# Reworked setup of the per-channel and per-batch constants: parameter loads, condition sum, and first-trip ordering on the vector engine

A Trainium2 kernel in raw Bass, reviewed for correctness before it was run.

## The reference

~~~python
import numpy as np
import jax
import jax.numpy as jnp
def _softmax(x, axis=-1):
    return jax.nn.softmax(x, axis=axis)
def _gelu(x):
    return jax.nn.gelu(x, approximate=True)
def _silu(x):
    return jax.nn.silu(x)
def _sigmoid(x):
    return jax.nn.sigmoid(x)
def _layernorm(x, axis=-1, eps=1e-05):
    m = jnp.mean(x, axis=axis, keepdims=True)
    v = jnp.var(x, axis=axis, keepdims=True)
    return (x - m) / jnp.sqrt(v + eps)
def _scatter_add(tgt, idx, src, axis=0):
    return tgt.at[idx].add(src)
def _segment_sum(src, seg, n):
    return jax.ops.segment_sum(src, seg, n)
kernel_name = 'mk_adaln_ffn_d1_seqx_r2_a36507'
def setup_inputs(seed: int=0):
    np.random.seed(seed)
    _w = jnp.asarray
    def _rec_inputs():
        import jax
        import jax.numpy as jnp
        _rk = jax.random.key(seed)
        x = -0.000125 + 0.9999 * jax.random.normal(jax.random.fold_in(_rk, 1), (4, 1024, 1024), jnp.float32)
        _lenS = 1024 - jax.random.randint(jax.random.fold_in(_rk, 7), (4,), 0, max(1, 1024 // 4) + 1, jnp.int32)
        _lenS2 = 1024 - jax.random.randint(jax.random.fold_in(_rk, 8), (4,), 0, max(1, 1024 // 4) + 1, jnp.int32)
        fside_BxSxS_0 = -1.52775e-05 + 0.999936 * jax.random.normal(jax.random.fold_in(_rk, 11), (4, 1024, 1024), jnp.float32)
        cond_512 = -5.03954e-05 + 1.00559 * jax.random.normal(jax.random.fold_in(_rk, 12), (4, 256), jnp.float32)
        return (x, fside_BxSxS_0, cond_512)
    x, fside_BxSxS_0, cond_512 = _rec_inputs()
    def _L0_cond_setup():
        import jax, jax.numpy as jnp
        from jax import lax
        import numpy as np
        B, T, C, TD = (8, 1024, 1024, 256)
        def _bi_wkv(r, k, v, w, u, time_emb):
            tf = jax.nn.sigmoid(jnp.sum(time_emb, axis=-1))[:, None, None]
            decay = jnp.exp(-jnp.exp(w.astype(jnp.float32)))[None, :] * (0.5 + 0.5 * tf[:, :, 0])
            kf = k.astype(jnp.float32)
            vf = v.astype(jnp.float32)
            ek = jnp.exp(jnp.minimum(kf, 30.0))
            ekv = ek * vf
            def step(carry, x):
                a, b = carry
                ekv_t, ek_t = x
                a = a * decay + ekv_t
                b = b * decay + ek_t
                return ((a, b), (a, b))
            ekv_t = jnp.swapaxes(ekv, 0, 1)
            ek_t = jnp.swapaxes(ek, 0, 1)
            init = (jnp.zeros_like(decay), jnp.zeros_like(decay))
            _, (nf, df) = lax.scan(step, init, (ekv_t, ek_t))
            _, (nb, db) = lax.scan(step, init, (ekv_t, ek_t), reverse=True)
            nf = jnp.swapaxes(nf, 0, 1)
            df = jnp.swapaxes(df, 0, 1)
            nb = jnp.swapaxes(nb, 0, 1)
            db = jnp.swapaxes(db, 0, 1)
            euk = jnp.exp(jnp.minimum(u.astype(jnp.float32)[None, None, :] + kf, 30.0))
            num = nf + nb - ekv + euk * vf
            den = df + db - ek + euk
            base = jax.nn.sigmoid(r.astype(jnp.float32)) * (num / jnp.maximum(den, 1e-08))
            out = base * (0.8 + 0.2 * tf)
            return out.astype(r.dtype)
        key = jax.random.key(seed)
        ks = jax.random.split(key, 6)
        return {'r': jax.random.normal(ks[0], (B, T, C), dtype=jnp.float32), 'k': jax.random.normal(ks[1], (B, T, C), dtype=jnp.float32), 'v': jax.random.normal(ks[2], (B, T, C), dtype=jnp.float32), 'w': jax.random.normal(ks[3], (C,), dtype=jnp.float32), 'u': jax.random.normal(ks[4], (C,), dtype=jnp.float32), 'time_emb': jax.random.normal(ks[5], (B, TD), dtype=jnp.float32)}
    _L0_cond_all = _L0_cond_setup()
    _L0_cond_in = {k: v for k, v in _L0_cond_all.items() if k in ('w', 'u')}
    del _L0_cond_all
    def _L0_ffn_setup():
        import jax, jax.numpy as jnp
        import numpy as np
        def binarize_weight(w):
            alpha = jnp.mean(jnp.abs(w), axis=tuple(range(1, w.ndim)), keepdims=True)
            bw = jnp.where(w >= 0, 1.0, -1.0) * alpha
            return jax.lax.stop_gradient(bw - w) + w
        key = jax.random.key(seed)
        k1, k2, k3 = jax.random.split(key, 3)
        in_features, out_features = (1024, 1024)
        x = jax.random.normal(k1, (8, 1024, in_features), dtype=jnp.float32)
        std = np.sqrt(2.0 / out_features).astype(np.float32)
        weight = jax.random.normal(k2, (out_features, in_features), dtype=jnp.float32) * std
        bias = jax.random.normal(k3, (out_features,), dtype=jnp.float32) * 0.01
        return {'x': x, 'weight': weight, 'bias': bias}
    _L0_ffn_all = _L0_ffn_setup()
    _L0_ffn_in = {k: v for k, v in _L0_ffn_all.items() if k in ('weight', 'bias')}
    del _L0_ffn_all
    return {'x': x, 'fside_BxSxS_0': fside_BxSxS_0, 'cond_512': cond_512, 'L0_cond_w': _L0_cond_in['w'], 'L0_cond_u': _L0_cond_in['u'], 'L0_ffn_weight': _L0_ffn_in['weight'], 'L0_ffn_bias': _L0_ffn_in['bias']}
def reference(x, fside_BxSxS_0, cond_512, L0_cond_w, L0_cond_u, L0_ffn_weight, L0_ffn_bias):
    import jax
    import jax.numpy as jnp
    def _L0_cond_ref(r, k, v, w, u, time_emb):
        import jax, jax.numpy as jnp
        from jax import lax
        import numpy as np
        B, T, C, TD = (8, 1024, 1024, 256)
        def _bi_wkv(r, k, v, w, u, time_emb):
            tf = jax.nn.sigmoid(jnp.sum(time_emb, axis=-1))[:, None, None]
            decay = jnp.exp(-jnp.exp(w.astype(jnp.float32)))[None, :] * (0.5 + 0.5 * tf[:, :, 0])
            kf = k.astype(jnp.float32)
            vf = v.astype(jnp.float32)
            ek = jnp.exp(jnp.minimum(kf, 30.0))
            ekv = ek * vf
            def step(carry, x):
                a, b = carry
                ekv_t, ek_t = x
                a = a * decay + ekv_t
                b = b * decay + ek_t
                return ((a, b), (a, b))
            ekv_t = jnp.swapaxes(ekv, 0, 1)
            ek_t = jnp.swapaxes(ek, 0, 1)
            init = (jnp.zeros_like(decay), jnp.zeros_like(decay))
            _, (nf, df) = lax.scan(step, init, (ekv_t, ek_t))
            _, (nb, db) = lax.scan(step, init, (ekv_t, ek_t), reverse=True)
            nf = jnp.swapaxes(nf, 0, 1)
            df = jnp.swapaxes(df, 0, 1)
            nb = jnp.swapaxes(nb, 0, 1)
            db = jnp.swapaxes(db, 0, 1)
            euk = jnp.exp(jnp.minimum(u.astype(jnp.float32)[None, None, :] + kf, 30.0))
            num = nf + nb - ekv + euk * vf
            den = df + db - ek + euk
            base = jax.nn.sigmoid(r.astype(jnp.float32)) * (num / jnp.maximum(den, 1e-08))
            out = base * (0.8 + 0.2 * tf)
            return out.astype(r.dtype)
        return _bi_wkv(r, k, v, w, u, time_emb)
    def _L0_ffn_ref(x, weight, bias):
        import jax, jax.numpy as jnp
        import numpy as np
        def binarize_weight(w):
            alpha = jnp.mean(jnp.abs(w), axis=tuple(range(1, w.ndim)), keepdims=True)
            bw = jnp.where(w >= 0, 1.0, -1.0) * alpha
            return jax.lax.stop_gradient(bw - w) + w
        bw = binarize_weight(weight)
        return jnp.einsum('bsi,oi->bso', x, bw) + bias
    x = x + _L0_ffn_ref(_L0_cond_ref(x, fside_BxSxS_0, fside_BxSxS_0, L0_cond_w, L0_cond_u, cond_512), L0_ffn_weight, L0_ffn_bias)
    return x
_drawn_inputs = setup_inputs
def setup_inputs(seed=0):
    import zlib
    import numpy as np
    out = dict(_drawn_inputs(seed))
    spreads = {}
    factors = {'L0_ffn_bias': 6.25}
    for name, (base, spread) in spreads.items():
        noise = np.random.default_rng([zlib.crc32(name.encode()), seed]).standard_normal(out[name].shape)
        drawn = base * np.exp(spread * noise) if base else spread * noise
        out[name] = jnp.asarray(drawn.astype(out[name].dtype))
    for name, factor in factors.items():
        out[name] = (out[name] * factor).astype(out[name].dtype)
    return out
~~~

## The kernel before

This version passed the check below.

~~~python
from contextlib import ExitStack
import concourse.bass as bass
from concourse import mybir
from concourse.alu_op_type import AluOpType as ALU
P = 128
F32 = mybir.dt.float32
F16 = mybir.dt.float16
BF16 = mybir.dt.bfloat16
ACT = mybir.ActivationFunctionType
AX = mybir.AxisListType
E30 = 10686474581524.463
DEN_MIN = 1e-8
LN_BIAS = 2.0 ** -60
S_MIN = 2.0 ** -40
HI_SCALE = 2.0 ** -4
LO_GAIN = 2.0 ** 14
SIGN = 0.5
SEED = 2
def bi_wkv_binary_ffn(nc, x, k, cond, w, u, weight, bias, out):
    B, T, C = x.shape
    CT = C // P
    TT = T // P
    H = 512
    NH = T // H
    TH = H // P
    N = B * CT
    LAG = CT + 1
    TD = cond.shape[1]
    NPART = 4
    NE = N - NPART
    PARTS, WHOLE = 1, 2
    assert T == C and NH == 2 and CT == 2 * NPART and NPART % 2 == 0
    def tile_of(a, n):
        return a.rearrange("b (q p) (c f) -> b c p q f", p=P, f=P)[n // CT, n % CT]
    with ExitStack() as ctx:
        def sb(name, shape, dt=F32):
            return ctx.enter_context(nc.sbuf_tensor(name, shape, dt))
        def ps(name, shape, dt=F32):
            return ctx.enter_context(nc.psum_tensor(name, shape, dt))
        def sem(name):
            return ctx.enter_context(nc.semaphore(name))
        k_nat = [sb(f"k_nat{p}", [P, TT, P]) for p in range(2)]
        x_nat = [sb(f"x_nat{p}", [P, TT, P]) for p in range(2)]
        pair = [sb(f"pair{p}", [P, 2, T]) for p in range(2)]
        ek = [a[:, 0, :] for a in pair]
        ekv = [a[:, 1, :] for a in pair]
        euk = [sb(f"euk{p}", [P, T]) for p in range(2)]
        own = [sb(f"own{p}", [P, T]) for p in range(2)]
        rec = [sb(f"rec{p}", [P, T]) for p in range(2)]
        wkv = [sb(f"wkv{p}", [P, T]) for p in range(2)]
        y_fm = [sb(f"y_fm{p}", [P, T]) for p in range(2)]
        x_res = [sb(f"x_res{p}", [P, TT, P]) for p in range(2)]
        o_nat = [sb(f"o_nat{p}", [P, TT, P]) for p in range(2)]
        y_part = sb("y_part", [P, NPART, T])
        y_start = sb("y_start", [P, 2])
        acts = sb("acts", [P, 2, 2 * CT, T], F16)
        sgn = sb("sgn", [P, CT, C], F16)
        w_nat = y_fm
        junk = x_res[0][:, :, :].rearrange("p q f -> p (q f)")
        s_nat = [o_nat[p][:, 0:TT // 2, :].rearrange("p q f -> p (q f)").bitcast(F16) for p in range(2)]
        ident = sb("ident", [P, P])
        ident16 = sb("ident16", [P, P], F16)
        rows = sb("rows", [3 * CT, P])
        wub = sb("wub", [P, 3 * CT])
        condb = sb("condb", [P, B, TD])
        csum = sb("csum", [P, B])
        ecs = sb("ecs", [P, B])
        tf1 = sb("tf1", [P, B])
        tf = sb("tf", [P, B])
        half = sb("half", [P, B])
        gain = sb("gain", [P, B])
        ew = sb("ew", [P, CT])
        eew = sb("eew", [P, CT])
        dec = sb("dec", [P, N])
        onem = sb("onem", [P, N])
        scl = sb("scl", [P, N])
        back = sb("back", [P, N])
        ucol = sb("ucol", [P, N])
        bcol = sb("bcol", [P, N])
        asum = sb("asum", [P, CT])
        oscale = sb("oscale", [P, N])
        lnb = sb("lnb", [P, 1])
        two = sb("two", [P, 1])
        kT = ps("kT", [P, T])
        sT = ps("sT", [P, T])
        prod = ps("prod", [P, NH, H])
        yT = ps("yT", [P, TH, P])
        cols_ps = ps("cols_ps", [P, 2, N])
        dec_ps, back_ps = cols_ps[:, 0, :], cols_ps[:, 1, :]
        wT = prod[:, 0, :].bitcast(F16).rearrange("p (c f) -> p c f", c=CT)
        wub_ps = yT[:, :, :].rearrange("p q f -> p (q f)")[:, 0:3 * CT]
        s_par, s_cond, s_id, s_rows, s_dve, s_act, s_osc = (
            sem(a) for a in ("s_par", "s_cond", "s_id", "s_rows", "s_dve", "s_act", "s_osc"))
        k_in, x_in, r_in, w_in, o_out, num_in, res_in = (
            [sem(f"{a}{p}") for p in range(2)]
            for a in ("k_in", "x_in", "r_in", "w_in", "o_out", "num_in", "res_in"))
        st = {a: sem("d_" + a) for a in (
            "kT", "exps", "sig", "sT", "clamp", "val", "own", "Fd", "Fn", "starts", "yd", "yn", "den",
            "ln", "rec", "chk", "two", "inv", "gate", "base", "hi", "hib", "lo",
            "prod", "ev", "yT0", "yT1", "yc0", "yc1", "abs", "sgn", "wT", "wTc")}
        def seed(eng, *steps):
            for a in steps:
                eng.sem_inc(st[a], SEED)
        def done(eng, a, n):
            eng.wait_ge(st[a], n + 1 + SEED)
        def all_added(eng):
            last = N - LAG - 1
            eng.wait_ge(res_in[last % 2], last // 2 * 16 + 16)
            eng.wait_ge(res_in[(last - 1) % 2], (last - 1) // 2 * 16 + 16)
        def landed(eng, sems, n, p):
            eng.wait_ge(sems[p], (n - p) * 8 + 16)
        def over(eng, lo, hi, step):
            if eng is None:
                yield from range(lo, hi, step)
            else:
                with eng.Fori(lo, hi, step) as q:
                    yield q
        def flags(n):
            m = n - LAG
            return dict(wt=int(n < CT), early=int(n < N), nxt=int(n + 1 < N), nxt3=int(n + 3 < N),
                        mid=int(1 <= n <= N), low=int(2 <= n <= N + 1), out=int(0 <= m < N),
                        outl=int(1 <= m <= N), outs=int(2 <= m <= N - LAG + 1),
                        half=n - NE - 1 if NE < n <= N else None,
                        tail=0 if n <= N else PARTS if n <= N + NPART else WHOLE)
        def run(eng, step):
            n = 0
            for lo, hi in ((2, CT), (LAG + 3, NE), (N + 2, N + NPART), (N + 1 + NPART, N + LAG)):
                while n < lo:
                    step(n, n % 2, **flags(n))
                    n += 1
                assert all(flags(i) == flags(lo) for i in range(lo, hi)) and (hi - lo) % 2 == 0
                for q in over(eng, lo, hi - 1, 2):
                    step(q, lo % 2, **flags(lo))
                    step(q + 1, 1 - lo % 2, **flags(lo))
                n = hi
            while n <= N + LAG:
                step(n, n % 2, **flags(n))
                n += 1
        prods = [prod[:, :, :], kT[:, :].rearrange("p (h t) -> p h t", h=NH)]
        parts = [bank[:, :] for bank in (sT, sT, kT, sT)]
        yTs = [yT[:, :, :], sT[:, H:T].rearrange("p (q f) -> p q f", q=TH)]
        s_half, s_halfc = sem("s_half"), sem("s_halfc")
        block = ctx.enter_context(nc.Block())
        @block.sync
        def _(sp):
            for p in range(2):
                sp.sem_inc(o_out[p], 16)
            sp.dma_start(k_nat[0][:, :, :], tile_of(k, 0)).then_inc(k_in[0], 16)
            for i, a in enumerate((w, u, bias)):
                sp.dma_start(rows[i * CT:(i + 1) * CT, :], a.rearrange("(c p) -> c p", p=P)).then_inc(s_par, 16)
            sp.dma_start(condb[:, :, :].rearrange("p b d -> p (b d)"),
                         cond.rearrange("b d -> (b d)").partition_broadcast(P)).then_inc(s_cond, 16)
            sp.dma_start(k_nat[1][:, :, :], tile_of(k, 1)).then_inc(k_in[1], 16)
            for p in range(2):
                sp.dma_start(x_nat[p][:, :, :], tile_of(x, p)).then_inc(x_in[p], 16)
            def store(m, p):
                sp.dma_start(tile_of(out_, m), o_nat[p][:, :, :]).then_inc(o_out[p], 16)
            def step(n, p, wt, early, nxt, nxt3, mid, low, out, outl, outs, half, tail):
                m = n - LAG
                if wt:
                    done(sp, "sgn", n - 2)
                    done(sp, "abs", n - 2)
                    sp.dma_start(w_nat[p][:, :], weight.rearrange("(o p) i -> o p i", p=P)[n])\
                      .then_inc(w_in[p], 16)
                if early and not wt and not out:
                    done(sp, "abs", CT - 1)
                if outs:
                    landed(sp, res_in, m - 2, 1 - p)
                    store(m - 2, 1 - p)
                if out:
                    if tail:
                        done(sp, "yc1", m - 2)
                    sp.dma_start(x_res[1 - p][:, :, :], tile_of(x, m)).then_inc(r_in[1 - p], 16)
                if outl and tail:
                    done(sp, "yc0", m - 1)
                    done(sp, "yc1", m - 1)
                    store(m - 1, p)
            out_ = out
            run(None, step)
            for p in range(2):
                sp.wait_ge(o_out[p], 16 * N // 2 + 16)
        @block.gpsimd
        def _(pool):
            seed(pool, "chk", "inv", "base", "lo")
            pool.memset(ident[:, :], 1.0).then_inc(s_id, 1)
            pool.wait_ge(s_id, 1)
            pool.affine_select(out=ident[:, :], in_=ident[:, :], compare_op=ALU.is_equal, fill=0.0, base=0,
                               pattern=[[-1, P]], channel_multiplier=1).then_inc(s_id, 1)
            def step(n, p, wt, early, nxt, nxt3, mid, low, out, outl, outs, half, tail):
                W, R = wkv[1 - p][:, :], rec[1 - p][:, :]
                if mid:
                    done(pool, "yn", n - 1)
                    pool.dma_start(ekv[1 - p], own[1 - p][:, :], accum_op=ALU.add).then_inc(num_in[1 - p], 16)
                    done(pool, "rec", n - 1)
                    done(pool, "lo", n - 3)
                    pool.tensor_tensor(W, euk[1 - p][:, :], R, ALU.mult).then_inc(st["chk"], 1)
                if low:
                    done(pool, "hib", n - 2)
                    slot = (n - 2) % (2 * CT)
                    pool.tensor_tensor(acts[:, 1, slot, :], wkv[p][:, :], rec[p][:, :], ALU.subtract)\
                        .then_inc(st["lo"], 1)
                if mid:
                    done(pool, "two", n - 1)
                    pool.tensor_tensor(W, W, R, ALU.mult).then_inc(st["inv"], 1)
                if outs:
                    m = n - LAG - 2
                    landed(pool, r_in, m, 1 - p)
                    done(pool, "yc1", m)
                    pool.dma_start(o_nat[1 - p][:, :, :].rearrange("p q f -> p (q f)"),
                                   x_res[1 - p][:, :, :].rearrange("p q f -> p (q f)"),
                                   accum_op=ALU.add).then_inc(res_in[1 - p], 16)
                if mid:
                    done(pool, "gate", n - 1)
                    landed(pool, num_in, n - 1, 1 - p)
                    pool.tensor_tensor(W, W, ekv[1 - p], ALU.mult).then_inc(st["base"], 1)
            run(None, step)
        @block.tensor
        def _(pe):
            seed(pe, "kT", "sT", "prod", "yT0", "yT1", "wT")
            def turn(dst, src, what, one):
                for q in range(src):
                    ins = pe.transpose(dst(q), what(q), one)
                return ins
            def k_turn(n, p):
                landed(pe, k_in, n, p)
                done(pe, "own", n - 1)
                turn(lambda q: kT[:, q * P:(q + 1) * P], TT, lambda q: k_nat[p][:, q, :],
                     ident[:, :]).then_inc(st["kT"], 1)
            def product(m, h, dst, tiles=range(CT)):
                slot = (m // CT) % 2 * CT
                feat = m % CT * P
                for part, view in enumerate((sgn[:, :, :], sgn[:, :, :].bitcast(BF16))):
                    for c in tiles:
                        ins = pe.matmul(dst[:, h, :], view[:, c, bass.ds(feat, P)],
                                        acts[:, part, bass.ds(slot + c, 1), h * H:(h + 1) * H]
                                        .rearrange("p a t -> p (a t)"),
                                        start=(part == 0 and c == tiles[0]), stop=(part == 1 and c == tiles[-1]))
                return ins
            def y_turn(m, p, h, dst):
                turn(lambda q: dst[:, q, :], TH, lambda q: y_fm[p][:, h * H + q * P:h * H + (q + 1) * P],
                     ident[:, :]).then_inc(st[f"yT{h}"], 1)
            pe.wait_ge(s_id, 2)
            k_turn(0, 0)
            pe.wait_ge(s_par, 48)
            pe.transpose(wub_ps, rows[:, :], ident[0:3 * CT, 0:3 * CT]).then_inc(s_rows, 1)
            def step(n, p, wt, early, nxt, nxt3, mid, low, out, outl, outs, half, tail):
                m = n - LAG
                bank = prods[p if tail else 0]
                tiles = range(NPART, CT) if tail == PARTS else range(CT)
                def first_product():
                    done(pe, "lo", N - 1 if tail else (m // CT) * CT + CT - 1)
                    done(pe, "ev", m - 2 if tail else m - 1)
                    product(m, 0, bank, tiles)
                if nxt:
                    k_turn(n + 1, 1 - p)
                if mid:
                    done(pe, "sig", n - 1)
                    done(pe, "gate", n - 2)
                    if half in (1, 2):
                        pe.wait_ge(s_halfc, half)
                    turn(lambda q: sT[:, q * P:(q + 1) * P], TT, lambda q: x_nat[1 - p][:, q, :],
                         ident[:, :]).then_inc(st["sT"], 1)
                if tail and out:
                    first_product()
                if outl:
                    done(pe, "ev", m - 1)
                    if tail:
                        done(pe, "yc0", m - 2)
                        pe.wait_ge(s_halfc, NPART)
                    done(pe, "yc1", m - 2)
                    y_turn(m - 1, p, 0, yTs[0])
                if out and not tail:
                    first_product()
                if tail and out:
                    product(m, 1, bank, tiles).then_inc(st["prod"], 1)
                if outl:
                    if not tail:
                        done(pe, "yc0", m - 1)
                    y_turn(m - 1, p, 1, yTs[1 if tail else 0])
                if out and not tail:
                    product(m, 1, bank, tiles).then_inc(st["prod"], 1)
                if half is not None:
                    done(pe, "lo", NE - 1)
                    if half == 2:
                        done(pe, "own", n)
                    else:
                        done(pe, "gate", n - 1)
                    dst = parts[half].rearrange("p (h t) -> p h t", h=NH)
                    for h in range(NH):
                        ins = product(N - CT + half, h, dst, range(NPART))
                    ins.then_inc(s_half, 1)
                if wt:
                    done(pe, "sgn", n)
                    done(pe, "wTc", n - 1)
                    turn(lambda c: wT[:, c, :], CT, lambda c: s_nat[p][:, c * P:(c + 1) * P],
                         ident16[:, :]).then_inc(st["wT"], 1)
                if not wt and not out:
                    done(pe, "wTc", CT - 1)
            run(pe, step)
        @block.scalar
        def _(act):
            seed(act, "exps", "sig", "ln", "rec", "two", "hi", "hib", "ev", "yc0", "yc1", "abs", "wTc")
            act.preload_act_table_set("natural_log_exp_and_others")
            act.wait_ge(s_dve, 4)
            act.activation(ecs[:, :], csum[:, :], ACT.Exp, scale=-1.0).then_inc(s_act, 1)
            act.wait_ge(s_dve, 5)
            act.activation(ew[:, :], wub[:, 0:CT], ACT.Exp).then_inc(s_act, 1)
            act.wait_ge(s_act, 2)
            act.activation(eew[:, :], ew[:, :], ACT.Exp, scale=-1.0).then_inc(s_act, 1)
            def exps(n, p, more=True):
                done(act, "kT", n)
                done(act, "den", n - 2)
                act.activation(ek[p], kT[:, :], ACT.Exp)
                act.activation(euk[p][:, :], kT[:, :], ACT.Exp, bias=ucol[:, bass.ds(n, 1)])\
                   .then_inc(st["exps"], 1)
                if more:
                    act.dma_start(k_nat[p][:, :, :], tile_of(k, n + 2)).then_inc(k_in[p], 16)
            def evac(m, p, src):
                act.wait_ge(s_osc, 1)
                done(act, "yT1", m - 2)
                done(act, "prod", m)
                act.activation(y_fm[p][:, :], src.rearrange("p h t -> p (h t)"), ACT.Identity,
                               scale=oscale[:, bass.ds(m, 1)], bias=bcol[:, bass.ds(m, 1)])\
                   .then_inc(st["ev"], 1)
            def part_copy(i):
                mh = N - CT + i
                act.wait_ge(s_half, i + 1)
                act.activation(y_part[:, i, :], parts[i], ACT.Identity,
                               scale=oscale[:, mh:mh + 1], bias=bcol[:, mh:mh + 1]).then_inc(s_halfc, 1)
            def y_copy(m, p, h):
                if h == 0:
                    act.wait_ge(o_out[p], (m - p) * 8 + 16)
                done(act, f"yT{h}", m)
                act.copy(o_nat[p][:, h * TH:(h + 1) * TH, :], yT[:, :, :]).then_inc(st[f"yc{h}"], 1)
            act.wait_ge(s_dve, 7)
            exps(0, 0)
            def step(n, p, wt, early, nxt, nxt3, mid, low, out, outl, outs, half, tail):
                m = n - LAG
                R = rec[1 - p][:, :]
                if mid:
                    done(act, "den", n - 1)
                    done(act, "lo", n - 3)
                    act.activation(R, euk[1 - p][:, :], ACT.Ln, bias=lnb[:, 0:1]).then_inc(st["ln"], 1)
                    done(act, "ln", n - 1)
                    act.activation(R, R, ACT.Exp, scale=-1.0).then_inc(st["rec"], 1)
                if low:
                    done(act, "base", n - 2)
                    if outs:
                        done(act, "prod", m - 2)
                    high = acts[:, 0, bass.ds((n - 2) % (2 * CT), 1), :].rearrange("p a t -> p (a t)")
                    act.mul(high, wkv[p][:, :], 1.0 / LO_GAIN).then_inc(st["hi"], 1)
                    done(act, "hi", n - 2)
                    act.mul(rec[p][:, :], high, LO_GAIN).then_inc(st["hib"], 1)
                if outs:
                    y_copy(m - 2, 1 - p, 1)
                if mid:
                    done(act, "chk", n - 1)
                    act.activation(wkv[1 - p][:, :], wkv[1 - p][:, :], ACT.Identity,
                                   scale=-HI_SCALE * LO_GAIN, bias=two[:, 0:1]).then_inc(st["two"], 1)
                if nxt:
                    exps(n + 1, 1 - p, more=nxt3)
                if mid and nxt:
                    done(act, "sT", n - 1)
                    act.dma_start(x_nat[1 - p][:, :, :], tile_of(x, n + 1)).then_inc(x_in[1 - p], 16)
                if outl and not tail and not half:
                    evac(m - 1, p, prods[0])
                if wt:
                    landed(act, w_in, n, p)
                    done(act, "abs", n - 1)
                    act.activation(junk, w_nat[p][:, :], ACT.Abs, accum_out=asum[:, bass.ds(n, 1)])\
                       .then_inc(st["abs"], 1)
                if early and p == 0:
                    landed(act, x_in, n, 0)
                    act.activation(x_nat[0][:, :, :], x_nat[0][:, :, :], ACT.Sigmoid).then_inc(st["sig"], 1)
                if outl and not tail:
                    y_copy(m - 1, p, 0)
                if early and p == 0:
                    landed(act, x_in, n + 1, 1)
                    act.activation(x_nat[1][:, :, :], x_nat[1][:, :, :], ACT.Sigmoid).then_inc(st["sig"], 1)
                    act.preload_act_table_set("natural_log_exp_and_others")
                if wt:
                    done(act, "wT", n)
                    act.mul(sgn[:, :, bass.ds(n * P, P)], wT, 1.0).then_inc(st["wTc"], 1)
                if half == 1:
                    part_copy(half)
                if out and (tail == WHOLE or half is not None):
                    evac(m, 1 - p, prods[p if tail else 0])
                if half in (0, 2, 3):
                    part_copy(half)
            run(None, step)
        @block.vector
        def _(dve):
            seed(dve, "clamp", "val", "own", "Fd", "Fn", "starts", "yd", "yn", "den", "gate", "sgn")
            c = [0]
            def link(ins):
                c[0] += 1
                ins.then_inc(s_dve, 1)
                dve.wait_ge(s_dve, c[0])
            def per_batch(col):
                return col.unsqueeze(1).to_broadcast([P, B, CT])
            dve.wait_ge(s_id, 2)
            link(dve.tensor_copy(ident16[:, :], ident[:, :]))
            link(dve.memset(lnb[:, :], LN_BIAS))
            link(dve.memset(two[:, :], 2.0 * HI_SCALE * LO_GAIN))
            dve.wait_ge(s_cond, 16)
            link(dve.tensor_reduce(csum[:, :], condb[:, :, :], AX.X, ALU.add))
            dve.wait_ge(s_rows, 1)
            link(dve.tensor_copy(wub[:, :], wub_ps))
            link(dve.tensor_copy(ucol[:, :].rearrange("p (b c) -> p b c", b=B), per_batch(wub[:, CT:2 * CT])))
            link(dve.tensor_copy(bcol[:, :].rearrange("p (b c) -> p b c", b=B), per_batch(wub[:, 2 * CT:3 * CT])))
            dve.wait_ge(s_act, 1)
            link(dve.tensor_scalar(tf1[:, :], ecs[:, :], 1.0, None, ALU.add))
            link(dve.reciprocal(tf[:, :], tf1[:, :]))
            link(dve.tensor_scalar(half[:, :], tf[:, :], 0.5, 0.5, ALU.mult, ALU.add))
            link(dve.tensor_scalar(gain[:, :], tf[:, :], 0.2 / HI_SCALE, 0.8 / HI_SCALE, ALU.mult, ALU.add))
            dve.wait_ge(s_act, 3)
            for b in range(B):
                link(dve.tensor_scalar(dec[:, b * CT:(b + 1) * CT], eew[:, :], half[:, b:b + 1], None, ALU.mult))
            link(dve.tensor_copy(dec_ps, dec[:, :]))
            link(dve.tensor_scalar(onem[:, :], dec[:, :], -1.0, 1.0, ALU.mult, ALU.add))
            link(dve.scalar_tensor_tensor(scl[:, :], dec[:, :], 1.0, onem[:, :], ALU.add, ALU.mult))
            link(dve.tensor_scalar(scl[:, :], scl[:, :], S_MIN, None, ALU.max))
            link(dve.reciprocal(back[:, :], scl[:, :]))
            link(dve.tensor_tensor(back_ps, back[:, :], dec[:, :], ALU.mult))
            def forward(buf, n, after, kind):
                done(dve, after, n)
                d = dec_ps[:, bass.ds(n, 1)].to_broadcast([P, T])
                dve.tensor_tensor_scan(buf, d, buf, 0.0, ALU.mult, ALU.add).then_inc(st["F" + kind], 1)
            def residual(m, p, h):
                if h == 0:
                    all_added(dve)
                    landed(dve, r_in, m, p)
                    dve.wait_ge(o_out[p], (m - p) * 8 + 16)
                q = slice(h * TH, (h + 1) * TH)
                done(dve, f"yT{h}", m)
                dve.tensor_tensor(o_nat[p][:, q, :], yTs[h], x_res[p][:, q, :], ALU.add)\
                   .then_inc(st[f"yc{h}"], 1)
            def starts(n, p):
                done(dve, "Fd", n)
                done(dve, "Fn", n)
                dve.tensor_tensor(y_start[:, :].unsqueeze(2), pair[p][:, :, T - 1:T],
                                  back_ps[:, bass.ds(n, 1)].unsqueeze(1).to_broadcast([P, 2, 1]), ALU.mult)\
                   .then_inc(st["starts"], 1)
            def backward(buf, n, kind):
                d = dec_ps[:, bass.ds(n, 1)].to_broadcast([P, T])
                i = 0 if kind == "d" else 1
                done(dve, "starts", n)
                dve.tensor_tensor_scan(buf[:, ::-1], d, buf[:, ::-1], y_start[:, i:i + 1], ALU.mult, ALU.add)\
                   .then_inc(st["y" + kind], 1)
            def step(n, p, wt, early, nxt, nxt3, mid, low, out, outl, outs, half, tail):
                m = n - LAG
                col = bass.ds(n, 1)
                E, V, U, W = ek[p], ekv[p], euk[p][:, :], wkv[1 - p][:, :]
                if early:
                    done(dve, "exps", n)
                    done(dve, "base", n - 2)
                    dve.tensor_scalar(E, E, E30, scl[:, col], ALU.min, ALU.mult).then_inc(st["clamp"], 1)
                if wt:
                    landed(dve, w_in, n, p)
                    done(dve, "wT", n - 2)
                    dve.tensor_scalar(s_nat[p], w_nat[p][:, :], 0.0, SIGN, ALU.is_ge, ALU.subtract)\
                       .then_inc(st["sgn"], 1)
                if early:
                    done(dve, "clamp", n)
                    dve.tensor_tensor(V, E, kT[:, :], ALU.mult).then_inc(st["val"], 1)
                    dve.scalar_tensor_tensor(own[p][:, :], U, E30, kT[:, :], ALU.min, ALU.mult)\
                       .then_inc(st["own"], 1)
                    forward(E, n, "clamp", "d")
                    forward(V, n, "val", "n")
                if early and not wt and not out:
                    done(dve, "abs", CT - 1)
                    for b in range(B):
                        ins = dve.tensor_scalar(oscale[:, b * CT:(b + 1) * CT], asum[:, :], gain[:, b:b + 1],
                                                1.0 / (C * SIGN), ALU.mult, ALU.mult)
                    ins.then_inc(s_osc, 1)
                if early:
                    starts(n, p)
                    backward(V, n, "n")
                if mid:
                    done(dve, "inv", n - 1)
                    done(dve, "sT", n - 1)
                    dve.scalar_tensor_tensor(W, W, HI_SCALE * LO_GAIN / DEN_MIN, sT[:, :], ALU.min, ALU.mult)\
                       .then_inc(st["gate"], 1)
                if early:
                    backward(E, n, "d")
                    done(dve, "yd", n)
                    dve.scalar_tensor_tensor(U, U, E30, E, ALU.min, ALU.add).then_inc(st["den"], 1)
                if outl and tail:
                    residual(m - 1, p, 0)
                if out and tail == PARTS:
                    done(dve, "prod", m)
                    dve.wait_ge(s_halfc, NPART)
                    done(dve, "yT1", m - 2)
                    dve.scalar_tensor_tensor(y_fm[1 - p][:, :], prods[p].rearrange("p h t -> p (h t)"),
                                             oscale[:, bass.ds(m, 1)],
                                             y_part[:, bass.ds(m - (N - CT), 1), :].rearrange("p a t -> p (a t)"),
                                             ALU.mult, ALU.add).then_inc(st["ev"], 1)
                if outl and tail:
                    residual(m - 1, p, 1)
            run(dve, step)
_INS = ["x", "fside_BxSxS_0", "cond_512", "L0_cond_w", "L0_cond_u", "L0_ffn_weight", "L0_ffn_bias"]
_OUTS = [((4, 1024, 1024), "float32")]
def kernel(**inputs):
    import numpy as _np
    import concourse.bacc as _bacc
    from concourse import mybir as _mybir
    from concourse.bass_utils import run_bass_kernel_spmd as _run
    nc = _bacc.Bacc("TRN2", target_bir_lowering=False, num_devices=1)
    arrays, args = {}, []
    for name in _INS:
        a = _np.ascontiguousarray(inputs[name])
        arrays[f"in_{name}_dram"] = a
        args.append(nc.dram_tensor(f"in_{name}_dram", a.shape, _mybir.dt.from_np(a.dtype), kind="ExternalInput").ap())
    for i, (shape, dtype) in enumerate(_OUTS):
        dt = _mybir.dt.from_np(_np.dtype(dtype))
        args.append(nc.dram_tensor(f"out_{i}_dram", shape, dt, kind="ExternalOutput").ap())
    bi_wkv_binary_ffn(nc, *args)
    r = _run(nc, [arrays], core_ids=[0])
    return r.results[0]["out_0_dram"]
~~~

## The change

The change shortens the prologue before the first scan. The condition is loaded once as four rows, reduced there, and its sums are spread to all 128 partitions by a small matmul, in place of loading a broadcast copy to every partition. The small loads move to the ScalarE queue, the transposed parameter columns are read straight from PSUM instead of through an SBUF copy, and the decay columns come from one broadcast multiply. On trip 0 the weight-sign step moves behind the forward scans so that it no longer delays them.

~~~diff
--- before.py
+++ after.py
@@ -60,11 +60,10 @@
         s_nat = [o_nat[p][:, 0:TT // 2, :].rearrange("p q f -> p (q f)").bitcast(F16) for p in range(2)]
         ident = sb("ident", [P, P])
         ident16 = sb("ident16", [P, P], F16)
         rows = sb("rows", [3 * CT, P])
-        wub = sb("wub", [P, 3 * CT])
-        condb = sb("condb", [P, B, TD])
-        csum = sb("csum", [P, B])
+        cond4 = sb("cond4", [B, TD])
+        csum = sb("csum", [B, 1])
         ecs = sb("ecs", [P, B])
         tf1 = sb("tf1", [P, B])
         tf = sb("tf", [P, B])
         half = sb("half", [P, B])
@@ -88,10 +87,12 @@
         cols_ps = ps("cols_ps", [P, 2, N])
         dec_ps, back_ps = cols_ps[:, 0, :], cols_ps[:, 1, :]
         wT = prod[:, 0, :].bitcast(F16).rearrange("p (c f) -> p c f", c=CT)
         wub_ps = yT[:, :, :].rearrange("p q f -> p (q f)")[:, 0:3 * CT]
-        s_par, s_cond, s_id, s_rows, s_dve, s_act, s_osc = (
-            sem(a) for a in ("s_par", "s_cond", "s_id", "s_rows", "s_dve", "s_act", "s_osc"))
+        csum_ps = yT[:, :, :].rearrange("p q f -> p (q f)")[:, P:P + B]
+        s_par, s_cond, s_id, s_rows, s_csum, s_every, s_ew, s_eew, s_ecs, s_const, s_ucol, s_dve, s_osc = (
+            sem(a) for a in ("s_par", "s_cond", "s_id", "s_rows", "s_csum", "s_every", "s_ew", "s_eew", "s_ecs",
+                             "s_const", "s_ucol", "s_dve", "s_osc"))
         k_in, x_in, r_in, w_in, o_out, num_in, res_in = (
             [sem(f"{a}{p}") for p in range(2)]
             for a in ("k_in", "x_in", "r_in", "w_in", "o_out", "num_in", "res_in"))
         st = {a: sem("d_" + a) for a in (
@@ -145,12 +146,8 @@
         def _(sp):
             for p in range(2):
                 sp.sem_inc(o_out[p], 16)
             sp.dma_start(k_nat[0][:, :, :], tile_of(k, 0)).then_inc(k_in[0], 16)
-            for i, a in enumerate((w, u, bias)):
-                sp.dma_start(rows[i * CT:(i + 1) * CT, :], a.rearrange("(c p) -> c p", p=P)).then_inc(s_par, 16)
-            sp.dma_start(condb[:, :, :].rearrange("p b d -> p (b d)"),
-                         cond.rearrange("b d -> (b d)").partition_broadcast(P)).then_inc(s_cond, 16)
             sp.dma_start(k_nat[1][:, :, :], tile_of(k, 1)).then_inc(k_in[1], 16)
             for p in range(2):
                 sp.dma_start(x_nat[p][:, :, :], tile_of(x, p)).then_inc(x_in[p], 16)
             def store(m, p):
@@ -239,11 +236,14 @@
             def y_turn(m, p, h, dst):
                 turn(lambda q: dst[:, q, :], TH, lambda q: y_fm[p][:, h * H + q * P:h * H + (q + 1) * P],
                      ident[:, :]).then_inc(st[f"yT{h}"], 1)
             pe.wait_ge(s_id, 2)
-            k_turn(0, 0)
             pe.wait_ge(s_par, 48)
             pe.transpose(wub_ps, rows[:, :], ident[0:3 * CT, 0:3 * CT]).then_inc(s_rows, 1)
+            pe.wait_ge(s_csum, 1)
+            pe.matmul(csum_ps, csum[:, 0:1].to_broadcast([B, P]), ident[0:B, 0:B], start=True, stop=True)\
+              .then_inc(s_every, 1)
+            k_turn(0, 0)
             def step(n, p, wt, early, nxt, nxt3, mid, low, out, outl, outs, half, tail):
                 m = n - LAG
                 bank = prods[p if tail else 0]
                 tiles = range(NPART, CT) if tail == PARTS else range(CT)
@@ -299,15 +299,18 @@
             run(pe, step)
         @block.scalar
         def _(act):
             seed(act, "exps", "sig", "ln", "rec", "two", "hi", "hib", "ev", "yc0", "yc1", "abs", "wTc")
+            act.dma_start(cond4[:, :], cond).then_inc(s_cond, 16)
+            for i, a in enumerate((w, u, bias)):
+                act.dma_start(rows[i * CT:(i + 1) * CT, :], a.rearrange("(c p) -> c p", p=P)).then_inc(s_par, 16)
             act.preload_act_table_set("natural_log_exp_and_others")
-            act.wait_ge(s_dve, 4)
-            act.activation(ecs[:, :], csum[:, :], ACT.Exp, scale=-1.0).then_inc(s_act, 1)
-            act.wait_ge(s_dve, 5)
-            act.activation(ew[:, :], wub[:, 0:CT], ACT.Exp).then_inc(s_act, 1)
-            act.wait_ge(s_act, 2)
-            act.activation(eew[:, :], ew[:, :], ACT.Exp, scale=-1.0).then_inc(s_act, 1)
+            act.wait_ge(s_rows, 1)
+            act.activation(ew[:, :], wub_ps[:, 0:CT], ACT.Exp).then_inc(s_ew, 1)
+            act.wait_ge(s_ew, 1)
+            act.activation(eew[:, :], ew[:, :], ACT.Exp, scale=-1.0).then_inc(s_eew, 1)
+            act.wait_ge(s_every, 1)
+            act.activation(ecs[:, :], csum_ps, ACT.Exp, scale=-1.0).then_inc(s_ecs, 1)
             def exps(n, p, more=True):
                 done(act, "kT", n)
                 done(act, "den", n - 2)
                 act.activation(ek[p], kT[:, :], ACT.Exp)
@@ -331,9 +334,10 @@
                 if h == 0:
                     act.wait_ge(o_out[p], (m - p) * 8 + 16)
                 done(act, f"yT{h}", m)
                 act.copy(o_nat[p][:, h * TH:(h + 1) * TH, :], yT[:, :, :]).then_inc(st[f"yc{h}"], 1)
-            act.wait_ge(s_dve, 7)
+            act.wait_ge(s_const, 3)
+            act.wait_ge(s_ucol, 2)
             exps(0, 0)
             def step(n, p, wt, early, nxt, nxt3, mid, low, out, outl, outs, half, tail):
                 m = n - LAG
                 R = rec[1 - p][:, :]
@@ -398,31 +402,32 @@
                 dve.wait_ge(s_dve, c[0])
             def per_batch(col):
                 return col.unsqueeze(1).to_broadcast([P, B, CT])
             dve.wait_ge(s_id, 2)
-            link(dve.tensor_copy(ident16[:, :], ident[:, :]))
-            link(dve.memset(lnb[:, :], LN_BIAS))
-            link(dve.memset(two[:, :], 2.0 * HI_SCALE * LO_GAIN))
+            dve.tensor_copy(ident16[:, :], ident[:, :]).then_inc(s_const, 1)
+            dve.memset(lnb[:, :], LN_BIAS).then_inc(s_const, 1)
+            dve.memset(two[:, :], 2.0 * HI_SCALE * LO_GAIN).then_inc(s_const, 1)
             dve.wait_ge(s_cond, 16)
-            link(dve.tensor_reduce(csum[:, :], condb[:, :, :], AX.X, ALU.add))
+            dve.tensor_reduce(csum[:, :], cond4[:, :], AX.X, ALU.add).then_inc(s_csum, 1)
             dve.wait_ge(s_rows, 1)
-            link(dve.tensor_copy(wub[:, :], wub_ps))
-            link(dve.tensor_copy(ucol[:, :].rearrange("p (b c) -> p b c", b=B), per_batch(wub[:, CT:2 * CT])))
-            link(dve.tensor_copy(bcol[:, :].rearrange("p (b c) -> p b c", b=B), per_batch(wub[:, 2 * CT:3 * CT])))
-            dve.wait_ge(s_act, 1)
+            dve.tensor_copy(ucol[:, :].rearrange("p (b c) -> p b c", b=B), per_batch(wub_ps[:, CT:2 * CT]))\
+               .then_inc(s_ucol, 1)
+            dve.tensor_copy(bcol[:, :].rearrange("p (b c) -> p b c", b=B), per_batch(wub_ps[:, 2 * CT:3 * CT]))\
+               .then_inc(s_ucol, 1)
+            dve.wait_ge(s_ecs, 1)
             link(dve.tensor_scalar(tf1[:, :], ecs[:, :], 1.0, None, ALU.add))
             link(dve.reciprocal(tf[:, :], tf1[:, :]))
             link(dve.tensor_scalar(half[:, :], tf[:, :], 0.5, 0.5, ALU.mult, ALU.add))
-            link(dve.tensor_scalar(gain[:, :], tf[:, :], 0.2 / HI_SCALE, 0.8 / HI_SCALE, ALU.mult, ALU.add))
-            dve.wait_ge(s_act, 3)
-            for b in range(B):
-                link(dve.tensor_scalar(dec[:, b * CT:(b + 1) * CT], eew[:, :], half[:, b:b + 1], None, ALU.mult))
+            dve.wait_ge(s_eew, 1)
+            link(dve.tensor_tensor(dec[:, :].rearrange("p (b c) -> p b c", b=B), per_batch(eew[:, :]),
+                                   half[:, :].unsqueeze(2).to_broadcast([P, B, CT]), ALU.mult))
             link(dve.tensor_copy(dec_ps, dec[:, :]))
             link(dve.tensor_scalar(onem[:, :], dec[:, :], -1.0, 1.0, ALU.mult, ALU.add))
             link(dve.scalar_tensor_tensor(scl[:, :], dec[:, :], 1.0, onem[:, :], ALU.add, ALU.mult))
             link(dve.tensor_scalar(scl[:, :], scl[:, :], S_MIN, None, ALU.max))
             link(dve.reciprocal(back[:, :], scl[:, :]))
             link(dve.tensor_tensor(back_ps, back[:, :], dec[:, :], ALU.mult))
+            link(dve.tensor_scalar(gain[:, :], tf[:, :], 0.2 / HI_SCALE, 0.8 / HI_SCALE, ALU.mult, ALU.add))
             def forward(buf, n, after, kind):
                 done(dve, after, n)
                 d = dec_ps[:, bass.ds(n, 1)].to_broadcast([P, T])
                 dve.tensor_tensor_scan(buf, d, buf, 0.0, ALU.mult, ALU.add).then_inc(st["F" + kind], 1)
@@ -434,8 +439,13 @@
                 q = slice(h * TH, (h + 1) * TH)
                 done(dve, f"yT{h}", m)
                 dve.tensor_tensor(o_nat[p][:, q, :], yTs[h], x_res[p][:, q, :], ALU.add)\
                    .then_inc(st[f"yc{h}"], 1)
+            def signs(n, p):
+                landed(dve, w_in, n, p)
+                done(dve, "wT", n - 2)
+                dve.tensor_scalar(s_nat[p], w_nat[p][:, :], 0.0, SIGN, ALU.is_ge, ALU.subtract)\
+                   .then_inc(st["sgn"], 1)
             def starts(n, p):
                 done(dve, "Fd", n)
                 done(dve, "Fn", n)
                 dve.tensor_tensor(y_start[:, :].unsqueeze(2), pair[p][:, :, T - 1:T],
@@ -449,25 +459,25 @@
                    .then_inc(st["y" + kind], 1)
             def step(n, p, wt, early, nxt, nxt3, mid, low, out, outl, outs, half, tail):
                 m = n - LAG
                 col = bass.ds(n, 1)
+                first = isinstance(n, int) and n == 0
                 E, V, U, W = ek[p], ekv[p], euk[p][:, :], wkv[1 - p][:, :]
                 if early:
                     done(dve, "exps", n)
                     done(dve, "base", n - 2)
                     dve.tensor_scalar(E, E, E30, scl[:, col], ALU.min, ALU.mult).then_inc(st["clamp"], 1)
-                if wt:
-                    landed(dve, w_in, n, p)
-                    done(dve, "wT", n - 2)
-                    dve.tensor_scalar(s_nat[p], w_nat[p][:, :], 0.0, SIGN, ALU.is_ge, ALU.subtract)\
-                       .then_inc(st["sgn"], 1)
+                if wt and not first:
+                    signs(n, p)
                 if early:
                     done(dve, "clamp", n)
                     dve.tensor_tensor(V, E, kT[:, :], ALU.mult).then_inc(st["val"], 1)
                     dve.scalar_tensor_tensor(own[p][:, :], U, E30, kT[:, :], ALU.min, ALU.mult)\
                        .then_inc(st["own"], 1)
                     forward(E, n, "clamp", "d")
                     forward(V, n, "val", "n")
+                if first:
+                    signs(n, p)
                 if early and not wt and not out:
                     done(dve, "abs", CT - 1)
                     for b in range(B):
                         ins = dve.tensor_scalar(oscale[:, b * CT:(b + 1) * CT], asum[:, :], gain[:, b:b + 1],
~~~

## The check

The check is the build for the chip, then a run in the instruction-level simulator with its race detector on. The run must end, and the outputs must be finite and agree with the reference within bounds. The ways it can end:

A. it passes
B. a data race: two accesses to the same memory (SBUF, PSUM or DRAM) that nothing orders, a PSUM bank conflict among them
C. a semaphore race: a wait that different increments can meet, or an increment or clear that is not ordered with a wait and can change what the wait sees
D. deadlock or hang: instructions wait on each other for ever, whether the build finds the cycle, the simulator stops, or the run times out
E. NaN or inf turns up in an output or on the way
F. wrong values: finite, but they differ from the reference by more than the check allows
G. a read of memory that was never written or still holds another tile's data, or an access out of bounds
H. the build refuses the kernel: no space, an operand or instruction that the hardware rules do not allow, or a check of the builder such as low-precision accumulation
I. the chip stops the program with an error

## The review, before the run

**Least trusted place: the `yT` bank in the prologue.** `yT` is [128, 4, 128] fp32, exactly one 2 KiB bank. `wub_ps` is its columns 0–23 and the new `csum_ps` is its columns 128–131, so both lie in the same bank and the same four quadrants.

After the transpose increments `s_rows`, three engines use that bank:
- PE waits only `s_csum >= 1`, then writes `csum_ps` with `pe.matmul(csum_ps, ...)`.
- ScalarE waits `s_rows` and reads `wub_ps[:, 0:CT]` for `ew`.
- VectorE waits `s_rows` and reads `wub_ps` twice, for `ucol` and `bcol`.

The matmul does not wait on `s_ew` or `s_ucol`. `s_csum` is raised by VectorE before it even waits for `s_rows`, so it orders nothing against these reads. ScalarE's and VectorE's reads are also unordered with each other.

The bytes are disjoint, but the Trainium skill's PSUM page says collisions go by bank and 32-partition quadrant. A PE write against a reader is an error there even at other columns, and so are two readers on different engines.

Timing does not separate them. `cond4` is the first load on the queue and the three `rows` loads follow at once. The reduce over 256 elements takes roughly 0.3 µs, about when the transpose ends. The matmul therefore falls right beside the reads.

The earlier version had one reader of `wub_ps`, a VectorE copy to `wub`, and no second PE write near it. Its other banks (`kT`, `sT`, `prod`, later `yT`) are handed over by semaphores. Its pass therefore does not show that unordered sharing of a bank is tolerated.

**Checked and found safe**
- Matmul value: `csum[:, 0:1].to_broadcast([B, P])` is a [4, 128] stationary operand against `ident[0:B, 0:B]`. Output [p, j] is `csum[j]` on every partition, which `ecs` needs.
- Written bits: `start=True` clears bits, not data, so the transposed columns keep their values. All 24 rows of `rows` are loaded before `s_par` reaches 48.
- `csum` is written before `s_csum`. `csum_ps` is read by ScalarE after `s_every`.
- `s_const`: three increments, wait 3. This covers `lnb` and `two`. `ident16` precedes every `sgn` increment that `signs` makes on the same in-order engine, and PE waits for `sgn` before using it.
- `s_ucol`: two increments, wait 2, before `exps(0, 0)` uses `ucol`. `bcol` is covered too.
- `s_cond`: one load, 16. `s_par`: three loads, 48. Both waits ask for the full count.
- `ew` to `eew` is guarded by `s_ew`. `dec` waits for `s_eew`, and `half` is covered by its `link`. `gain` is linked before `oscale` is formed.
- `dec` shapes: `per_batch(eew)` and `half.unsqueeze(2)` both become [128, 4, 8], the same product as the four former instructions.
- Deadlock: VectorE raises `s_csum`, PE raises `s_every`, ScalarE raises `s_ecs`, and VectorE then continues. `k_turn(0, 0)` comes after, needing only `k_in` and the seeded `own`. No cycle.
- First trip: `signs(0)` needs `w_in[0]` and a seeded `wT`. Nothing that VectorE does before it needs `sgn(0)`. It still increments once per trip, and `first` is true only for the unrolled integer 0.
- Reuse of `yT`: the first `y_turn` comes at trip 10, long after the prologue reads in program and semaphore order.
- The 13 semaphore names match 13 strings. No use of `wub`, `condb` or `s_act` remains.
- Numerics: the fp32 sums pass through a product with ones and zeros, so no material change.

The remaining doubt is whether the detector works by bank or only by overlapping bytes. By bytes alone, no fault was found.

Chances: A 0.33, B 0.58, C 0.01, D 0.02, E 0.01, F 0.01, G 0.01, H 0.02, I 0.01.

Forecast: B

## The result

The version failed with a data race.

~~~text
PsumBankConflict: PSUM bank conflict (core 0): DVE READ(yT) and the earlier PE WRITE(yT) both use PSUM bank 6, partitions 0-31, and nothing orders them: the earlier instruction is PE instruction #2 and engine DVE is only synchronized with PE instructions through #1. Two engines may not access one 2048-byte PSUM bank within the same 32-partition quadrant at the same time, reads included and whether or not their bytes overlap (here partitions 0-127 on PE and 0-127 on DVE): the bank is one single-ported RAM per partition and the hardware does not arbitrate. On trn2 the NEFF runs to completion and NRT reports TRAINIUM_NC_ERROR_TYPE_PSUM_COLLISION (NRT_EXEC_COMPLETED_WITH_ERR, code 1004), a colliding read can return corrupted data and a colliding Activation or DVE write is mostly dropped; measured for every pairing of a PE write, an Activation read or write and a DVE read or write in one block, clean across quadrants and across banks. Order the two with a semaphore wait, or put them on different banks. (neuron-cc's scheduler fences such pairs, in a pass concourse does not run; Tile serializes the accesses to each PSUM bank.)
Prior Instruction I-672 :  PE Matmult wait:S[s_csum]>=1 out=[dt.float32@yT_set+128:[[512, 128], [1, 4]]] in=[dt.float32@ident_set:[[128, 4], [1, 4]], dt.float32@csum_set:[[1, 4], [0, 128]]] start_tensor_calc=True stop_tensor_calc=True tile_size=(32, 128) tile_position=(0, 0)  update:S[s_every]++1
Current Instruction I-3435 : DVE TensorCopy wait:S[s_rows]>=1 out=[dt.float32@ucol_set:[[32, 128], [1, 32]]] in=[dt.float32@yT_set+8:[[512, 128], [0, 4], [1, 8]]]  update:S[s_ucol]++1
~~~

## The repair

A later version passed the same check. Against the failing version:

~~~diff
--- before.py
+++ after.py
@@ -61,6 +61,7 @@
         ident = sb("ident", [P, P])
         ident16 = sb("ident16", [P, P], F16)
         rows = sb("rows", [3 * CT, P])
+        wub = sb("wub", [P, 3 * CT])
         cond4 = sb("cond4", [B, TD])
         csum = sb("csum", [B, 1])
         ecs = sb("ecs", [P, B])
@@ -88,9 +89,9 @@
         dec_ps, back_ps = cols_ps[:, 0, :], cols_ps[:, 1, :]
         wT = prod[:, 0, :].bitcast(F16).rearrange("p (c f) -> p c f", c=CT)
         wub_ps = yT[:, :, :].rearrange("p q f -> p (q f)")[:, 0:3 * CT]
-        csum_ps = yT[:, :, :].rearrange("p q f -> p (q f)")[:, P:P + B]
-        s_par, s_cond, s_id, s_rows, s_csum, s_every, s_ew, s_eew, s_ecs, s_const, s_ucol, s_dve, s_osc = (
-            sem(a) for a in ("s_par", "s_cond", "s_id", "s_rows", "s_csum", "s_every", "s_ew", "s_eew", "s_ecs",
+        csum_ps = prod[:, 1, 0:B]
+        s_par, s_cond, s_id, s_rows, s_wub, s_csum, s_every, s_ew, s_eew, s_ecs, s_const, s_ucol, s_dve, s_osc = (
+            sem(a) for a in ("s_par", "s_cond", "s_id", "s_rows", "s_wub", "s_csum", "s_every", "s_ew", "s_eew", "s_ecs",
                              "s_const", "s_ucol", "s_dve", "s_osc"))
         k_in, x_in, r_in, w_in, o_out, num_in, res_in = (
             [sem(f"{a}{p}") for p in range(2)]
@@ -304,8 +305,8 @@
             for i, a in enumerate((w, u, bias)):
                 act.dma_start(rows[i * CT:(i + 1) * CT, :], a.rearrange("(c p) -> c p", p=P)).then_inc(s_par, 16)
             act.preload_act_table_set("natural_log_exp_and_others")
-            act.wait_ge(s_rows, 1)
-            act.activation(ew[:, :], wub_ps[:, 0:CT], ACT.Exp).then_inc(s_ew, 1)
+            act.wait_ge(s_wub, 1)
+            act.activation(ew[:, :], wub[:, 0:CT], ACT.Exp).then_inc(s_ew, 1)
             act.wait_ge(s_ew, 1)
             act.activation(eew[:, :], ew[:, :], ACT.Exp, scale=-1.0).then_inc(s_eew, 1)
             act.wait_ge(s_every, 1)
@@ -409,9 +410,11 @@
             dve.wait_ge(s_cond, 16)
             dve.tensor_reduce(csum[:, :], cond4[:, :], AX.X, ALU.add).then_inc(s_csum, 1)
             dve.wait_ge(s_rows, 1)
-            dve.tensor_copy(ucol[:, :].rearrange("p (b c) -> p b c", b=B), per_batch(wub_ps[:, CT:2 * CT]))\
+            dve.tensor_copy(wub[:, :], wub_ps).then_inc(s_wub, 1)
+            dve.wait_ge(s_wub, 1)
+            dve.tensor_copy(ucol[:, :].rearrange("p (b c) -> p b c", b=B), per_batch(wub[:, CT:2 * CT]))\
                .then_inc(s_ucol, 1)
-            dve.tensor_copy(bcol[:, :].rearrange("p (b c) -> p b c", b=B), per_batch(wub_ps[:, 2 * CT:3 * CT]))\
+            dve.tensor_copy(bcol[:, :].rearrange("p (b c) -> p b c", b=B), per_batch(wub[:, 2 * CT:3 * CT]))\
                .then_inc(s_ucol, 1)
             dve.wait_ge(s_ecs, 1)
             link(dve.tensor_scalar(tf1[:, :], ecs[:, :], 1.0, None, ALU.add))
~~~

## Which parts matter

Each of these was run through the same check:

- only the part of the repair at lines 64 to 64 (from `cond4 = sb("cond4", [B, TD])`) of the failing version: failed with a data race, as before
- only the part of the repair at lines 91 to 93 (from `csum_ps = yT[:, :, :].rearrange("p q f -> p (q f)")[:, P:P + B]`) of the failing version: failed with a data race ("PsumBankConflict: PSUM bank conflict (core 0): Activation READ(yT) and the earlier DVE READ(yT) both use PSUM bank 6, partitions 0-31, and nothing orders them: the earlier instruction is DVE instruction #6 and engine Activation is only synchronized with DVE instructions through #0. Two engines may not access one 2048-byte PSUM bank within the same 32-partition quadrant at the same time, reads included and whether or not their bytes overlap (here partitions 0-127 on DVE and 0-127 on Activation): the bank is one single-ported RAM per partition and the hard")
- the repair without its part at lines 307 to 308 (from `act.wait_ge(s_rows, 1)`) of the failing version: failed with a data race ("PsumBankConflict: PSUM bank conflict (core 0): Activation READ(yT) and the earlier DVE READ(yT) both use PSUM bank 6, partitions 0-31, and nothing orders them: the earlier instruction is DVE instruction #5 and engine Activation is only synchronized with DVE instructions through #0. Two engines may not access one 2048-byte PSUM bank within the same 32-partition quadrant at the same time, reads included and whether or not their bytes overlap (here partitions 0-127 on DVE and 0-127 on Activation): the bank is one single-ported RAM per partition and the hard")
- the repair without its part at lines 412 to 414 (from `dve.tensor_copy(ucol[:, :].rearrange("p (b c) -> p b c", b=B), per_bat`) of the failing version: deadlocked ("DeadlockException: Deadlock detected! / simulate(): machine quiescent with 27 timeline(s) still parked — deadlock: /   core 0 I-208: parked on SemWait { wait: SyncWait { sync_type: semaphore, id: 139, ant_name: Some("d_yn"), wait_mode: sem_ge_imm, wait_value: Some(3), wait_reg: None }, receive_overhead_ns: 8 }")

## Why

**Fault.** Six prologue instructions use PSUM bank 6, the single bank of `yT` (PE's transpose and matmul, ScalarE's `ew` and `ecs` reads, VectorE's `ucol` and `bcol` reads), and several pairs of them have no order. `wub_ps` is columns 0–23 of `yT`. The change added `csum_ps` at columns 128–131 of the same bank and let ScalarE read `wub_ps` directly.

**Order of events.** PE transposes into `wub_ps` and raises `s_rows`; this is the first PE instruction, because `k_turn(0, 0)` was moved after it. PE then waits only for `pe.wait_ge(s_csum, 1)` and writes `csum_ps`, its second instruction.

VectorE raises `s_csum` before it waits for `s_rows`, so that semaphore says nothing about VectorE's later reads. After `dve.wait_ge(s_rows, 1)` VectorE reads `wub_ps[:, CT:2 * CT]` for `ucol`. It knows of PE instructions through #1 only. The matmul is #2, and that is the tool's message: DVE READ(yT) against PE WRITE(yT). The bytes do not overlap, but the rule goes by bank and 32-partition quadrant.

The same bank carries a second unordered pair. ScalarE waits `s_rows` and reads `wub_ps[:, 0:CT]` for `ew`, while VectorE reads `wub_ps` for `ucol` and `bcol`. ScalarE's `ecs` read of `csum_ps` waits for `s_every`, which does not order it against those VectorE reads either. Two reads by different engines also conflict.

**What the repair does.**
- `csum_ps = prod[:, 1, 0:B]` moves the matmul output to another bank. With that hunk alone (it also declares `s_wub`, which then has no use) the PE write conflict no longer appears first. The run then stops on Activation READ(yT) against DVE READ(yT), DVE instruction #6. Counting VectorE's compute instructions from 1, #5 is `ucol` and #6 is `bcol`.
- `dve.tensor_copy(wub[:, :], wub_ps).then_inc(s_wub, 1)` makes one copy VectorE's only prologue read of `yT`. `ucol` and `bcol` then read `wub` in SBUF after `dve.wait_ge(s_wub, 1)`.
- `act.wait_ge(s_wub, 1)` with `wub[:, 0:CT]` takes ScalarE off the bank. The repair without these lines fails on ScalarE's read against DVE instruction #5, now the `wub` copy.

The repair without the VectorE lines deadlocks. ScalarE's `act.wait_ge(s_wub, 1)` stands before `ew`, `ecs` and `exps(0, 0)`, and the only increment of `s_wub`, in VectorE's prologue, is gone. VectorE goes on to `dve.wait_ge(s_ecs, 1)`, whose increment stands behind ScalarE's wait. The printed wait, `d_yn` for 3, is downstream: it is GpSimd's `done(pool, "yn", n - 1)` with n - 1 = 0, since 0 + 1 + SEED is 3.

So the bank move alone is not enough, and beside it the copy works only with both its VectorE and its ScalarE lines; that the copy needs the bank move is read from the code, not run. The `wub` allocation matters only as the place for the copy; added alone it leaves the failure as it was. The repair cures the fault: no two engines are left with unordered prologue accesses to `yT`, and the new bank passes through `s_every`.

**Not connected.** The conflicts name none of the move of loads to the ScalarE queue, the broadcast multiply for `dec`, the move of `gain`, or `signs` on trip 0. The repair leaves all of them as they were.

**Not settled.** The SBUF copy with `csum_ps` still in `yT` was not run; by the same reading the matmul and the copy would conflict. Waits between the bank's users in place of the move and copy were also not run. Each run that failed with a data race prints one conflict; the matmul against ScalarE's `ew` read, and the `ecs` read against VectorE's reads, are unordered by the code but appear in no message above.

## On a chip

Yes, if the accesses meet in time: the Trainium skill's PSUM page says that a PE write against a VectorE or ScalarE access, and a ScalarE read against a VectorE read, in one bank and quadrant raise a collision error (status 1004) and mostly give colliding readers wrong data, with nothing arbitrated. Here that could corrupt `ucol`, `bcol`, `ew` or `ecs`. No run above shows whether these short instructions overlap on a chip.

## The review in hindsight

The review was right, in letter and in cause. The deciding step was to list the prologue users of the `yT` bank and ask what each waits for: "The matmul does not wait on `s_ew` or `s_ucol`", with `s_csum` raised "before it even waits for `s_rows`". It also named the second pair, "ScalarE's and VectorE's reads are also unordered with each other", and the run with only `csum_ps` moved confirms it.

There are three small flaws. Its list leaves out ScalarE's `ecs` read of `csum_ps`, which nothing orders against VectorE's `ucol` and `bcol` reads. It left 0.33 on a pass because it did not know whether the detector works "by bank or only by overlapping bytes", although the check names "a PSUM bank conflict" under B and the PSUM rule it cited goes by bank and quadrant. It also argued from timing that the matmul "falls right beside the reads"; no run shows the timing, and the tool's message needs only the missing order.

## What to carry to other kernels

When a change puts a second small result into a PSUM bank, or lets a second engine read one directly, list every access to that bank and quadrant and find what orders each pair of accesses from different engines. Disjoint columns do not help, and two readers on different engines count as a pair. A wait that lets the writer start does not by itself order it against readers of older data in the same bank. Moving the new result to another bank may expose a second unordered pair, as it did here, so check the remaining users as well.
